# A change to a kernel

A Trainium2 kernel in raw Bass. Each change is traced through the code before it is run; then its result is given, and at the end why.

## The inputs

From the reference program:

~~~python
kernel_name = 'mk_recurrent_d2_jaxref_r8_8d0fa4'
~~~

The reference program's inputs, by name, type and shape:

~~~text
L0_attn_x: float32 [16, 256, 128]
L0_attn_Wq: float32 [128, 128]
L0_attn_Wk: float32 [128, 128]
L0_attn_Wv: float32 [128, 128]
L0_attn_Wf1: float32 [128, 16]
L0_attn_Wf2: float32 [16, 128]
L0_attn_Wbeta: float32 [128, 8]
L0_attn_Wog1: float32 [128, 16]
L0_attn_Wog2: float32 [16, 128]
L0_attn_norm_w: float32 [128]
L0_attn_Wo: float32 [128, 128]
L0_ffn_gate_w: float32 [64, 128]
L0_ffn_gate_bias: float32 [64]
L0_ffn_We_gate: float32 [64, 128, 64]
L0_ffn_We_up: float32 [64, 128, 64]
L0_ffn_We_down: float32 [64, 64, 128]
L0_ffn_Ws_gate: float32 [128, 64]
L0_ffn_Ws_up: float32 [128, 64]
L0_ffn_Ws_down: float32 [64, 128]
L1_attn_wq: float32 [128, 32]
L1_attn_bq: float32 [32]
L1_attn_wqc: float32 [32, 0]
L1_attn_bqc: float32 [0]
L1_attn_wqr: float32 [128, 128]
L1_attn_bqr: float32 [128]
L1_attn_wkv: float32 [128, 32]
L1_attn_bkv: float32 [32]
L1_attn_wkr: float32 [128, 128]
L1_attn_bkr: float32 [128]
L1_attn_wkc: float32 [32, 0]
L1_attn_bkc: float32 [0]
L1_attn_wv: float32 [32, 128]
L1_attn_bv: float32 [128]
L1_attn_wo: float32 [128, 128]
L1_attn_bo: float32 [128]
L1_ffn_gate: float32 [128, 16]
L1_ffn_W1: float32 [16, 128, 256]
L1_ffn_b1: float32 [16, 256]
L1_ffn_W2: float32 [16, 256, 128]
L1_ffn_b2: float32 [16, 128]
~~~

## The kernel

This version passes the check below. Parts that the changes do not touch are left out, as marked.

~~~python
from contextlib import ExitStack
import numpy as np
import concourse.bass as bass
from concourse import mybir
F32 = mybir.dt.float32
F32R = mybir.dt.float32r
BF16 = mybir.dt.bfloat16
ALU = mybir.AluOpType
ACT = mybir.ActivationFunctionType
AX = mybir.AxisListType
P = 128
B, N, D = 16, 256, 128
TP = 32
NT = N // TP
TOK = B * TP
NS = TOK // P
BS = P // TP
LN_EPS = 1e-5
H0, HD0 = 8, 16
# ... lines 20 to 26 left out
E0, F0, K0, G0, TG0 = 64, 64, 8, 8, 4
EG0 = E0 // G0
PAIRS = E0 // 2
ROUTE_SCALE = 2.5
NEG = -1e30
SLOTS = 3 * PAIRS + 2
STEPS = 9
H1, HD1, DC1 = 16, 8, 32
E1, F1, K1 = 16, 256, 3
class Count:
    def __init__(self, tile, per_tile):
        self.base, self.per_tile, self.n = tile * per_tile, per_tile, 0
    def next(self, k=1):
        self.n += k
# ... lines 41 to 47 stand in the diff
            return ctx.enter_context(nc.sbuf_tensor(name, shape, dt))
        ident = sb("ident", [P, P])
        onehot = sb("onehot", [P, E0])
        tri = sb("tri", [P, G0 * G0])
        bias64 = sb("bias64", [P, E0])
        eps = sb("eps", [P, 2])
        carrier = sb("carrier", [P, 1])
        wf1 = sb("wf1", [P, 2, HD0])
        wf1T = sb("wf1T", [HD0, 2, P])
        wf2 = sb("wf2", [HD0, 2, D])
        wbeta = sb("wbeta", [P, H0])
# ... lines 59 to 67 stand in the diff
        xn = sb("xn", [P, NS, D])
        stat = sb("stat", [P, 2, NS])
        xt_hi, xt_lo = ([sb(f"xt_{part}{i}", [P, TOK], F32R) for i in range(2)] for part in ("hi", "lo"))
        zs = sb("zs", [P, NS, ZW])
        biased = sb("biased", [P, NS, E0])
        top_of_group = sb("top_of_group", [P, NS * G0, 8])
        mine = sb("mine", [P, NS, G0])
        cmp_gt = sb("cmp_gt", [P, NS, G0, G0])
        masked = sb("masked", [P, NS, E0])
        top8 = sb("top8", [P, NS, 8])
        replaced = sb("replaced", [P, NS, E0])
# ... lines 79 to 88 stand in the diff
        g_out = zs[:, 1, 0:TOK].rearrange("p (s c) -> p s c", s=NS)
        zr = [sb(f"zr{i}", [P, TP, ZR]) for i in range(2)]
        prod = sb("prod", [P, TP, HD0])
        raws = sb("raws", [P, TP, 4, HD0])
        sums = sb("sums", [P, TP, 4])
        coef = sb("coef", [P, 6, TP])
        q_k = [sb(f"q_k{i}", [P, TP]) for i in range(2)]
        ynorm = sb("ynorm", [P, TP])
        products = sb("products", [P, 4, HD0, HD0])
        part = sb("part", [P, HD0, HD0])
        wp = products[:, :, :, :].rearrange("p a b c -> p (a b c)")[:, 0:ZW].rearrange("p (h c) -> p h c", h=H0)
        w3 = [sb(f"w3_{i}", [P, TP, HD0]) for i in range(2)]
        yo = sb("yo", [P, TP, HD0])
        rs = ctx.enter_context(nc.psum_tensor("rs", [P, 4, HD0, HD0], F32))
# ... lines 103 to 109 left out
        s_x = sem("x_loaded")
# ... lines 111 to 145 left out
        s_dn = sem("moe_hidden_used")
# ... lines 147 to 151 left out
        s_gst = sem("gate_stored")
# ... lines 153 to 164 left out
        s_yst = sem("y_stored")
# ... lines 166 to 174 left out
        UNITS = len(UNITS_AT)
# ... lines 176 to 184 left out
        CH = 16
# ... lines 186 to 188 left out
        def _(sp):
            xr = d["L0_attn_x"].rearrange("(s b) (t n) d -> t b n s d", b=BS, n=TP)
            def load_x(t):
                for b in range(BS):
                    src = xr[bass.ds(t, 1), b].rearrange("o n s d -> (o n) s d")
                    sp.dma_start(x_sb[TP * b:TP * (b + 1), :, :], src).then_inc(s_x, 16)
            load_x(0)
            sp.dma_start(ident[:, :], d["c_ident"]).then_inc(s_small, 16)
            sp.dma_start(onehot[:, :], d["c_onehot"]).then_inc(s_small, 16)
            sp.dma_start(tri[:, :], d["c_tri"].rearrange("(o c) -> o c", o=1).to_broadcast([P, G0 * G0])).then_inc(s_small, 16)
            sp.dma_start(bias64[:, :], d["L0_ffn_gate_bias"].rearrange("(o c) -> o c", o=1).to_broadcast([P, E0])).then_inc(s_small, 16)
# ... lines 200 to 204 left out
            for at, name in ((ZQ, "L0_attn_Wq"), (ZK, "L0_attn_Wk"), (ZV, "L0_attn_Wv")):
                sp.dma_start(wp[:, :, at:at + HD0], d[name].rearrange("i (h c) -> i h c", h=H0)).then_inc(s_small, 16)
            sp.dma_start(wbeta[:, :], d["L0_attn_Wbeta"]).then_inc(s_small, 16)
            names = ("L0_ffn_We_gate", "L0_ffn_We_up")
            def load_chunk(k):
# ... lines 210 to 212 left out
                dst = stages[k % 3]
                if w < 2:
                    src = d[names[w]][c * CH:(c + 1) * CH].rearrange("e i f -> i e f")
                    sp.dma_start(dst[:, 0:CH * F0].rearrange("p (e f) -> p e f", e=CH), src).then_inc(s_stage[k % 3], 16)
                else:
                    sp.dma_start(dst[:, 0:F0], d["L0_ffn_Ws_gate"]).then_inc(s_stage[k % 3], 16)
                    sp.dma_start(dst[:, F0:2 * F0], d["L0_ffn_Ws_up"]).then_inc(s_stage[k % 3], 16)
            for k in range(3):
                load_chunk(k)
            def pass_z(t, par, later):
                for s in range(NS):
# ... lines 224 to 226 left out
                    for b in range(BS):
                        if later and (s, b) == (0, 1):
                            sp.wait_ge(s_po, (t - 1) * POST)
                        sp.dma_start(z_dram[bass.ds(t, 1), s, b].rearrange("o h n c -> (o n) h c"),
                                     zs[TP * b:TP * (b + 1), s, :].rearrange("p (h c) -> p h c", h=H0)).then_inc(s_zst, 16)
                sp.wait_ge(s_zst, (t + 1) * (16 * NS * BS))
                sp.dma_start(zr[par][:, :, 0:ZC], z_dram[bass.ds(t, 1)].rearrange("o s b h n c -> (o s b h) n c")).then_inc(s_zld, 16)
            def store_gate(t):
                sp.wait_ge(s_g, t + 1)
                sp.dma_start(g_dram[bass.ds(t, 1)].rearrange("o s p c -> (o p) s c"), g_out).then_inc(s_gst, 16)
            def store_y(t):
                sp.wait_ge(s_yo, t + 1)
                sp.dma_start(y_dram[bass.ds(t, 1)].rearrange("o q n c -> (o q) n c"), yo[:, :, :]).then_inc(s_yst, 16)
# ... lines 240 to 242 left out
            sp.dma_start(wd[:, 0:PAIRS, :], d["L0_ffn_We_down"].rearrange("(p a) f n -> (a f) p n", a=2)).then_inc(s_wd, 16)
            sp.dma_start(wd[0:F0, PAIRS, :], d["L0_ffn_Ws_down"]).then_inc(s_wd, 16)
            sp.wait_ge(s_xc, 1)
            load_x(1)
            def tile(t, par, first, ahead, load):
# ... lines 248 to 251 left out
                if not ahead:
                    store_gate(t - 1)
                if load:
                    sp.wait_ge(s_xc, t + 2)
                    load_x(t + 2)
            tile(0, 0, True, True, True)
            with sp.Fori(0, NT // 2 - 2) as i:
                tile(i * 2 + 1, 1, False, True, True)
                tile(i * 2 + 2, 0, False, True, True)
# ... lines 261 to 268 stand in the diff
        def _(pool):
            pool.memset(eps[:, 0:1], LN_EPS).then_inc(s_eps, 1)
            pool.memset(eps[:, 1:2], RNN_EPS).then_inc(s_eps, 1)
            def products(t, par):
                q, k, f = (field(par, at) for at in (ZQ, ZK, ZF))
# ... lines 274 to 301 left out
            def gated(t, par):
                pool.wait_ge(s_yst, t * 16)
                pool.tensor_tensor(yo[:, :, :], field(par, VAL), wide(q_k[par][:, :], HD0), ALU.mult).then_inc(s_po, 1)
                pool.wait_ge(s_st, (t + 1) * (STEPS * TP))
# ... lines 306 to 314 left out
            for k, (w, c) in enumerate(chunks):
# ... lines 316 to 321 left out
                for m, (hi, lo, at, n, off) in enumerate(parts):
                    src = stages[k % 3][:, off:off + n]
                    pool.tensor_scalar(hi[:, at:at + n], src, 1.0, 1.0, ALU.mult, ALU.mult).then_inc(s_hi_tmp, 1)
                    pool.wait_ge(s_hi_tmp, k + 1 + m)
                    pool.tensor_tensor(lo[:, at:at + n], src, hi[:, at:at + n].bitcast(F32), ALU.subtract).then_inc(s_split, 1)
            def tile(t, par, first, ahead):
                for p in range(PAIRS + 1):
# ... lines 329 to 338 left out
                    if p < PAIRS:
                        if p > 0 or not first:
                            pool.wait_ge(s_h, t * (PAIRS + 1) + p)
                        pool.tensor_tensor(hid1[:, :], g, u, ALU.mult).then_inc(s_h1, 1)
                        pool.wait_ge(s_h1, t * PAIRS + (p + 1))
                        if p >= 2 or not first:
                            pool.wait_ge(s_dn, t * (PAIRS + 1) + (p - 1))
                        pool.tensor_tensor(hid[:, (p + par) % 2, :], hid1[:, :], c, ALU.mult).then_inc(s_h, 1)
                    else:
                        pool.wait_ge(s_dn, t * (PAIRS + 1) + (p - 1))
                        pool.tensor_tensor(hid[0:F0, (p + par) % 2, :], g[0:F0], u[0:F0], ALU.mult).then_inc(s_h, 1)
            tile(0, 0, True, True)
            with pool.Fori(0, NT // 2 - 1) as i:
# ... lines 352 to 357 stand in the diff
        def _(act):
            act.wait_ge(s_eps, 2)
            act.wait_ge(s_small, SMALL * 16)
            act.activation(wp[:, :, ZB], wbeta[:, :], ACT.Copy).then_inc(s_w12, 1)
            act.wait_ge(s_w1t_ps, 1)
            act.activation(wf1T[:, :, :], pb[0:HD0, 0, 0:2 * P].rearrange("p (a b) -> p a b", a=2), ACT.Copy).then_inc(s_w1t, 1)
            act.wait_ge(s_w12_ps, 1)
            for a, at in ((0, ZF), (1, ZG)):
                act.activation(wp[:, :, at:at + HD0], pb[:, 2, D * a:D * (a + 1)].rearrange("p (h c) -> p h c", h=H0),
                               ACT.Copy).then_inc(s_w12, 1)
            def norm(t):
# ... lines 369 to 371 left out
                act.activation(stat[:, 1, :], stat[:, 0, :], ACT.Sqrt, bias=eps[:, 0:1], scale=1.0 / D).then_inc(s_std, 1)
            def project(t, par, k, side):
# ... lines 374 to 379 left out
                if k == 0:
                    act.wait_ge(s_zst, t * (16 * NS * BS))
# ... lines 382 to 387 left out
            def gate_sums(t):
                act.wait_ge(s_dn, (t + 1) * (PAIRS + 1))
                act.wait_ge(s_zst, (t + 2) * (16 * NS * BS))
# ... lines 391 to 406 left out
            def key_norm(t):
                act.wait_ge(s_kk, t + 1)
                act.activation(root, sums[:, :, 0], ACT.Sqrt, bias=eps[:, 1:2]).then_inc(s_kn, 1)
            def out_norm(t):
                act.wait_ge(s_yy, t + 1)
                act.activation(ynorm[:, :], ynorm[:, :], ACT.Sqrt, bias=eps[:, 1:2], scale=1.0 / HD0).then_inc(s_yn, 1)
            def tile(t, par, first, ahead):
                if first:
                    act.wait_ge(s_split, len(chunks) + 1)
                for r in range(SLOTS):
# ... lines 417 to 426 left out
                    if ahead and what == 0 and p in UNITS_AT:
                        if p == UNITS_AT[3]:
                            act.wait_ge(s_gst, t * 16)
# ... lines 430 to 437 left out
                    if what == 0 and (p >= RING or not first):
                        act.wait_ge(s_h, t * (PAIRS + 1) + (p - RING + 1))
                    dst = (act_g, act_u, act_c)[what][0:n, p % RING, :]
                    act.activation(dst, pb[0:n, what, :], ACT.Silu if what == 0 else ACT.Copy).then_inc(s_ev, 1)
# ... lines 442 to 460 left out
        def _(pe):
# ... lines 462 to 475 left out
            def project(t, par, k, side):
                bank = pb[:, side, :]
                hi, lo = xt_hi[par], xt_lo[par]
# ... lines 479 to 504 left out
            def down(t, par, p):
# ... lines 506 to 518 left out
            def experts(t, par, first, ahead):
# ... lines 520 to 524 left out
                for p in range(PAIRS + 1):
# ... lines 526 to 542 left out
                    for what, (w_hi, w_lo) in enumerate(((wg_hi, wg_lo), (wu_hi, wu_lo))):
                        r = 3 * p + what
                        slot_free(r)
                        if p < PAIRS:
                            at = slice(2 * F0 * p, 2 * F0 * (p + 1))
                            last = split3(pb[:, what, :], w_hi[:, at], w_lo[:, at], xt_hi[par][:, :], xt_lo[par][:, :])
                        else:
                            at = slice(E0 * F0, (E0 + 1) * F0)
# ... lines 551 to 583 left out
        def _(dve):
# ... lines 585 to 625 left out
            def route(t, stage):
# ... lines 627 to 694 left out
                elif stage == 27:
                    after(57)
                    dve.tensor_copy(cws[:, :, 0:E0], chosen).then_inc(s_rt, 1)
                else:
                    after(58)
                    dve.tensor_tensor(cws[:, :, E0:2 * E0], chosen, cws[:, :, 0:E0].bitcast(F32), ALU.subtract).then_inc(s_cws, 1)
# ... lines 701 to 724 left out
            state, x1, x2 = (rs[:, j] for j in range(3))
            r, w1 = rs[:, 3, 0], rs[:, 3, 1]
# ... lines 727 to 739 left out
            def step(t, par, n, first, ahead):
                z = zr[par]
                at = t * (STEPS * TP) + STEPS * n
                two = lambda a: z[:, n, a:a + 2 * HD0].rearrange("p (j k) -> p j k", j=2).unsqueeze(2).to_broadcast([P, 2, HD0, HD0])
                row = lambda a: z[:, n:n + 1, a:a + HD0].to_broadcast([P, HD0, HD0])
# ... lines 745 to 747 left out
                dve.wait_ge(s_st, at)
                dve.tensor_tensor(products[:, 2:4], two(ZG), twice, ALU.mult).then_inc(s_st, 1)
                dve.tensor_tensor(products[:, 0:2], two(ZF), twice, ALU.mult).then_inc(s_st, 1)
                dve.wait_ge(s_st, at + 1)
                dve.tensor_reduce(rs[:, 3, 0:2], products[:, 2:4], AX.X, ALU.add).then_inc(s_st, 1)
                dve.wait_ge(s_st, at + 2)
                dve.tensor_reduce(w3[par][:, n, :], products[:, 1], AX.X, ALU.add).then_inc(s_st, 1)
                dve.wait_ge(s_st, at + 3)
                dve.tensor_tensor(r, r, z[:, n, VAL:VAL + HD0], ALU.add).then_inc(s_st, 1)
                dve.tensor_tensor(x1, row(ZA), over(w1, HD0), ALU.mult).then_inc(s_st, 1)
                dve.wait_ge(s_st, at + 5)
                dve.tensor_tensor(x2, row(ZK), over(r, HD0), ALU.mult).then_inc(s_st, 1)
                dve.wait_ge(s_st, at + 6)
                dve.tensor_tensor(part[:, :, :], products[:, 0], x1, ALU.add).then_inc(s_st, 1)
                between(t, par, n, 0, first, ahead)
                dve.wait_ge(s_st, at + 8)
                dve.tensor_tensor(state, part[:, :, :], x2, ALU.add).then_inc(s_st, 1)
# ... lines 765 to 780 left out
                coefficients(0, 0, stage)
            tile(0, 0, True, True)
            with dve.Fori(0, NT // 2 - 1) as i:
                tile(i * 2 + 1, 1, False, True)
                tile(i * 2 + 2, 0, False, True)
# ... lines 786 to 830 stand in the diff
        stat = sb("stat", [P, 5, NS])
        xt = [sb(f"xt{i}", [P, 2, TOK], F32R) for i in range(2)]
        rope = sb("rope", [P, 3, TOK])
        logits = sb("logits", [P, NS, E1])
        raw = sb("raw", [P, NS, E1])
# ... lines 836 to 839 left out
        gT = sb("gT", [P, TOK])
        HR = 4
        hid = sb("hid", [P, HR, TOK])
        acc = sb("acc", [P, NS, D])
        qb = [b[:, :].rearrange("p (h n) -> p h n", h=H1) for b in (big0, big1)]
        kr = xt[0][:, :, :].rearrange("p a n -> p (a n)"), wqk[:, :, :, :].rearrange("p a j n -> p (a j n)")
        rep = sb("rep", [P, 4, 4, P], F32R)
# ... lines 847 to 853 stand in the diff
        place = 0
        def carve(pattern, **sizes):
            nonlocal place
            n = int(np.prod(list(sizes.values())))
            place += n
            assert place <= E1 * F1
            return big2[:, place - n:place].rearrange(pattern, **sizes)
        ckv_b = carve("p (o n) -> p o n", o=1, n=N)[:, 0, :]
        VC = P // 4
        vp = [hid[:, 2 * i:2 * i + 2, :].rearrange("p k (h c) -> p k h c", h=H1) for i in range(2)]
        pt = carve("p (a n) -> p a n", a=4, n=3 * N)
        o_raw = rope[:, 0:2, :]
        rec = sb("rec", [P, 2, H1])
        o_tok = carve("p (k c) -> p k c", k=2, c=D)
        oT = carve("p (o n) -> p o n", o=1, n=N)[:, 0, :]
        x2b = xs[:, 0:2, :], xs[:, 2:4, :]
        g1b = gs[:, 0:2, :], gs[:, 2:4, :]
        prodb = ys[:, 0:2, :]
# ... lines 872 to 889 stand in the diff
        s_ln = sem("m_ln_chain")
        s_x2 = sem("m_x2_ready")
        s_x2st = sem("m_x2_stored")
        s_xc, s_sq, s_var, s_std, s_xn = (sem("m_" + n) for n in ("centred", "squared", "variance_summed", "std_ready", "normalised"))
        s_xt_ps, s_xth, s_xtl = sem("m_xT_in_psum"), sem("m_xT_hi_ready"), sem("m_xT_lo_ready")
# ... lines 895 to 944 left out
        UNITS = ["k"] * 2 + ["q_dve", "q_act"] + ["max0"] * 8 + ["max1"] * 8 + ["v", "mT"]
# ... lines 946 to 950 left out
        def read(b, i):
            if BY_ACT[i]:
                return s_ua_act, b * N_ACT + sum(BY_ACT[:i + 1])
            return s_ua_dve, b * N_DVE + (i + 1 - sum(BY_ACT[:i + 1]))
# ... lines 955 to 999 stand in the diff
                r = dst.rearrange("(s b) (t n) d -> t b n s d", b=BS, n=TP)
                for b in range(BS):
                    sp.dma_start(r[bass.ds(t, 1), b].rearrange("o n s d -> (o n) s d"), src[TP * b:TP * (b + 1)]).then_inc(signal, 16)
            def pass_x2(t, more):
                sp.wait_ge(s_x2, t + 1)
                store_tile(x2_dram, xs[:, :, :], t, s_x2st)
                if more:
                    sp.wait_ge(s_x2st, (t + 1) * (16 * BS))
                    sp.wait_ge(s_xc, t + 1)
                    load(t + 1)
            def store_gate(t):
                sp.wait_ge(s_g1, t + 1)
                store_tile(g1_dram, acc[:, :, :], t, s_g1st)
# ... lines 1013 to 1024 left out
            sp.wait_ge(s_x2st, NT * (16 * BS))
            sp.wait_ge(s_g1st, NT * 16 * BS)
# ... lines 1027 to 1032 left out
            def finish(b, par, more):
                sp.wait_ge(s_done, b + 1)
                sp.dma_start(out_dram[bass.ds(b, 1)].rearrange("o (k n) d -> n (o k) d", k=2), outb).then_inc(s_ost, 16)
                if more:
                    load_b(b + 2, par)
            with sp.Fori(0, B // 2 - 1) as i:
                for par in range(2):
                    finish(i * 2 + par, par, True)
            finish(B - 2, 0, False)
            finish(B - 1, 1, False)
# ... lines 1043 to 1052 stand in the diff
            pool.memset(ckvT[DC1:DC1 + 1, :, :], 1.0).then_inc(s_init, 1)
            pool.wait_ge(s_init, 10)
            with pool.Fori(0, NT) as t:
                at = bass.ds(t * TP, TP)
                for j, (hi, lo) in enumerate(((qh, ql), (kh, kl))):
                    pool.wait_ge(s_qkh, t * 2 + (j + 1))
                    pool.tensor_tensor(lo[:, :, at], rope[:, 2 * j, :].rearrange("p (b n) -> p b n", n=TP), hi[:, :, at].bitcast(F32), ALU.subtract).then_inc(s_qkl, 1)
            pool.wait_ge(s_w2o, NT * E1)
            pool.memset(ckv_b, 0.0).then_inc(s_init, 1)
            for i in range(2):
                pool.wait_ge(s_init, 11 + 2 * i)
                pool.memset(vp[i], 0.0).then_inc(s_init, 1)
                pool.wait_ge(s_init, 12 + 2 * i)
                pool.memset(vp[i][:, :, :, HD1:HD1 + 1], 1.0).then_inc(s_init, 1)
        @block.scalar
        def _(act):
            act.wait_ge(s_w, NW * 16)
# ... lines 1070 to 1074 left out
            act.wait_ge(s_init, 9)
            def front(t, par, stage):
# ... lines 1077 to 1082 left out
                elif stage == "sqrt":
                    act.wait_ge(s_var, t + 1)
                    act.activation(stat[:, 3, :], stat[:, 2, :], ACT.Sqrt, bias=eps[:, 0:1], scale=1.0 / D).then_inc(s_std, 1)
# ... lines 1086 to 1091 left out
            def tile(t, par, ahead):
                act.wait_ge(s_kv_ps, t + 1)
                act.wait_ge(s_w1s, 4)
                at = bass.ds(t * TP, TP)
                act.activation(ckvT[0:DC1, :, at], pb[0:DC1, 0, :].rearrange("p (b n) -> p b n", n=TP), ACT.Gelu,
                               bias=cols[0:DC1, 2 * E1 + 3:2 * E1 + 4]).then_inc(s_kv, 1)
                act.wait_ge(s_gT_ps, t + 1)
                act.activation(gT[0:E1, :], pb[0:E1, 1, :], ACT.Copy).then_inc(s_gT, 1)
                act.wait_ge(s_b2, t + 1)
                act.wait_ge(s_g1st, t * (16 * BS))
                act.activation(acc[:, :, :], pb[:, 7, :].rearrange("p (s c) -> p s c", s=NS), ACT.Copy).then_inc(s_acc0, 1)
                for r in range(2 * E1):
                    if r == 2:
                        for j in range(2):
                            act.wait_ge(s_rope_done, t * 2 + (j + 1))
                            act.activation(rope[:, 2 * j, :], rope[:, 2 * j, :], ACT.Gelu).then_inc(s_gelu, 1)
                    if r in (6, 8):
                        j = r // 2 - 3
                        act.wait_ge(s_gelu, t * 2 + (j + 1))
                        act.activation((qh, kh)[j][:, :, at], rope[:, 2 * j, :].rearrange("p (b n) -> p b n", n=TP), ACT.Copy).then_inc(s_qkh, 1)
# ... lines 1112 to 1126 left out
            def a_unit(b, par, i):
                if i == 0:
                    act.activation(ckv_b[0:DC1 + 1, :], ckvT[0:DC1 + 1, bass.ds(b, 1), :].rearrange("p o n -> p (o n)"), ACT.Copy).then_inc(s_ckb, 1)
                if not BY_ACT[i]:
                    return
                src = pb[:, i % 2, :]
                act.wait_ge(s_ua, b * NU + (i + 1))
                if UNITS[i] == "k":
                    act.activation(kr[par][:, 512 * i:512 * (i + 1)], src, ACT.Copy).then_inc(s_ua_act, 1)
# ... lines 1136 to 1145 left out
            def x_unit(b, par, u):
                act.wait_ge(s_st, b * XU + (u + 1))
                act.wait_ge(s_pv, b * (XU // 2) + max(u // 2 - 1, 0))
                at = 512 * (2 + 2 * (u % 2)) + N
# ... lines 1150 to 1177 left out
        def _(pe):
# ... lines 1179 to 1191 left out
            def front(t, par, stage):
                hi, lo = xt[par][:, 0, :], xt[par][:, 1, :]
# ... lines 1194 to 1216 left out
            def tile(t, par, ahead):
                hi, lo = xt[par][:, 0, :], xt[par][:, 1, :]
# ... lines 1219 to 1227 left out
                for e in range(E1 + 1):
                    if ahead and e in PE_AT:
                        front(t + 1, 1 - par, PE_AT[e])
                    if e < E1:
                        for a in range(2):
# ... lines 1233 to 1239 left out
                            at = slice(P * r, P * (r + 1))
# ... lines 1241 to 1263 left out
            def a_unit(b, par, i):
# ... lines 1265 to 1269 left out
                if u == "k" or u[0] == "q":
                    hi, lo, kind = (kh, kl, 2) if u == "k" else (qh, ql, 0)
# ... lines 1272 to 1323 left out
            def o_unit(b, i):
                if i == O_TB:
                    pe.wait_ge(s_raw, b + 1)
                    for g in range(4):
                        for k in range(2):
                            src = o_raw[:, g // 2, N * (g % 2) + P * k:N * (g % 2) + P * (k + 1)]
# ... lines 1330 to 1365 left out
        def _(dve):
            def over(ap, n):
                return ap.unsqueeze(len(ap.shape)).to_broadcast([*ap.shape, n])
            half = D // 2
            dve.wait_ge(s_w, NW * 16)
            dve.wait_ge(s_init, 9)
            for j in range(2):
                w, hi = wproj[:, j, :], wqk_hi[:, 2 * j, :]
                dve.tensor_copy(hi, w).then_inc(s_prep, 1)
                dve.tensor_scalar(wqk_hi[:, 2 * j + 1, 0:half], w[:, half:D], -1.0, None, ALU.mult).then_inc(s_prep, 1)
                dve.tensor_copy(wqk_hi[:, 2 * j + 1, half:D], w[:, 0:half]).then_inc(s_prep, 1)
                dve.wait_ge(s_prep, 6 * j + 3)
                whole = hi.bitcast(F32)
                dve.tensor_tensor(wqk_lo[:, 2 * j, :], w, whole, ALU.subtract).then_inc(s_prep, 1)
                dve.tensor_tensor(wqk_lo[:, 2 * j + 1, 0:half], whole[:, half:D], w[:, half:D], ALU.subtract).then_inc(s_prep, 1)
                dve.tensor_tensor(wqk_lo[:, 2 * j + 1, half:D], w[:, 0:half], whole[:, 0:half], ALU.subtract).then_inc(s_prep, 1)
# ... lines 1382 to 1388 stand in the diff
            dve.memset(mhl[:, :, :].bitcast(F32), 0.0).then_inc(s_mz, 1)
            dve.wait_ge(s_mz, 1)
            dve.wait_ge(s_cols, 2)
            def mix(t, par, stage):
                if stage == 0:
                    dve.wait_ge(s_gld, t * 16 + 16)
                    dve.wait_ge(s_x, (t + 1) * (16 * BS))
                    dve.wait_ge(s_s_ps, t + 1)
                    dve.tensor_tensor(xc[:, :, :], pb[:, 1, :].rearrange("p (s c) -> p s c", s=NS), gs[:, :, :], ALU.mult).then_inc(s_ln, 1)
                    dve.wait_ge(s_ln, t * LN + 1)
                    dve.tensor_tensor(xs[:, :, :], xs[:, :, :], xc[:, :, :], ALU.add).then_inc(s_x2, 1)
                    dve.wait_ge(s_x2, t + 1)
                    dve.tensor_reduce(stat[:, 0, :], xs[:, :, :], AX.X, ALU.add).then_inc(s_ln, 1)
# ... lines 1402 to 1404 left out
                    dve.tensor_tensor(xc[:, :, :], xs[:, :, :], over(stat[:, 1, :], D), ALU.add).then_inc(s_xc, 1)
# ... lines 1406 to 1413 left out
                else:
                    dve.wait_ge(s_xth, t + 1)
                    dve.tensor_tensor(xt[par][:, 1, :], pb[:, 0, :], xt[par][:, 0, :].bitcast(F32), ALU.subtract).then_inc(s_xtl, 1)
            def turn(t):
                dve.wait_ge(s_qkl, t * 2)
                at = bass.ds(t * TP, TP)
                for j in range(2):
                    for m, (bias, table) in enumerate(((cols[:, 2 * E1 + j:2 * E1 + j + 1], cosT), (rcols[:, j:j + 1], sinT))):
# ... lines 1422 to 1424 left out
                        dst = rope[:, (2 * j, 1)[m], :].rearrange("p (b n) -> p b n", n=TP)
# ... lines 1426 to 1429 left out
                    dve.tensor_tensor(rope[:, 2 * j, :], rope[:, 2 * j, :], rope[:, 1, :], ALU.add).then_inc(s_rope_done, 1)
            peak, total = row1[:, 0, :], row1[:, 1, :]
            def centre(t):
# ... lines 1433 to 1436 left out
                dve.tensor_tensor(logits[:, :, :], lg, over(peak, E1), ALU.subtract).then_inc(s_cen, 1)
# ... lines 1438 to 1469 left out
            def selectors(i):
                dst = (rep[:, :, :, :].rearrange("p k g r -> p (k g r)"), esel[:, :, :].rearrange("p h m -> p (h m)"))[i // 2]
                dve.wait_ge(s_rep_ld, 16 * (i + 1))
                dve.tensor_copy(dst[:, STAGED * (i % 2):STAGED * (i % 2 + 1)], rep_stage).then_inc(s_rep, 1)
            def experts(t, par, ahead):
                dve.wait_ge(s_gt, t + 1)
                dve.wait_ge(s_acc0, t + 1)
                for e in range(E1):
# ... lines 1478 to 1484 left out
                    for s in range(NS):
                        sub = slice(P * s, P * (s + 1))
# ... lines 1487 to 1491 left out
                turn(t)
                experts(t, par, ahead)
                if ahead:
                    route(t + 1, 1 - par)
            for stage in range(4):
# ... lines 1497 to 1510 stand in the diff
            tile(NT - 2, 0, True)
            tile(NT - 1, 1, False)
            def a_unit(b, par, i):
                if BY_ACT[i]:
                    return
                src, u = pb[:, i % 2, :], UNITS[i]
                dve.wait_ge(s_ua, b * NU + (i + 1))
                if u == "q_dve":
                    for g in range(2):
                        q = src[:, N * g:N * (g + 1)].unsqueeze(1).to_broadcast([P, 4, N])
                        last = dve.tensor_tensor(qb[par][:, 4 * g:4 * (g + 1), :], q, over(qmask[:, :], N), ALU.mult)
# ... lines 1522 to 1524 left out
                src = src.rearrange("p (h n) -> p h n", h=2)[:, :, 0:P * (k + 1)]
                dve.tensor_reduce(mrow[:, k, 2 * j:2 * j + 2], src, AX.X, ALU.max).then_inc(s_ua_dve, 1)
                if i == NU - 3:
# ... lines 1528 to 1530 left out
                    dve.tensor_tensor(mhl[:, :, H1:2 * H1], mrow[:, :, :], mhl[:, :, 0:H1].bitcast(F32), ALU.subtract).then_inc(s_mhl, 1)
            def o_unit(b, par, n, i):
# ... lines 1533 to 1541 left out
                if i == O_END:
                    dve.wait_ge(s_wo, b + 1)
                    dve.wait_ge(s_g1l[par], n * 16 + 16)
                    dve.tensor_tensor(prodb, pb[:, 7, 0:N].rearrange("p (k c) -> p k c", k=2), g1b[par], ALU.mult).then_inc(s_fin, 1)
# ... lines 1546 to 1560 left out
            both(None, B - 2, None, 0, B // 2 - 1)
            both(None, B - 1, None, 1, B // 2 - 1)
def build(nc, d, out):
    def scratch(name, *shape):
        return nc.dram_tensor(name, shape, F32).ap()
    z = scratch("z_scratch", NT, NS, BS, H0, TP, ZC)
    y = scratch("y_scratch", NT, P, TP, HD0)
    g0 = scratch("g0_scratch", NT, NS, P, D)
    x2 = scratch("x2_scratch", B, N, D)
    g1 = scratch("g1_scratch", B, N, D)
# ... lines 1571 to 1578 stand in the diff
        "c_ident": np.eye(P, dtype=f),
        "c_onehot": np.tile(np.eye(E0, dtype=f), (2, 1)),
        "c_tri": np.tril(np.ones((G0, G0), f), -1).reshape(-1),
        "c_rot": np.roll(np.eye(P, dtype=f), D // 2, axis=1) * np.where(np.arange(P) < D // 2, 1, -1).astype(f)[:, None],
        "c_qmask": np.repeat(np.eye(4, dtype=f), P // 4, axis=0),
        "c_mask": np.where(np.arange(P)[None, :] > np.arange(P)[:, None], f(NEG), f(0)),
    }
    freq = (1.0 / 10000.0 ** (np.arange(0, D, 2, dtype=f) / f(D))).astype(f)
    angle = np.arange(N, dtype=f)[:, None] * freq[None, :]
    angle = np.concatenate([angle, angle], -1)
    c["c_cosT"] = np.ascontiguousarray(np.cos(angle).T)
    c["c_sinT"] = np.ascontiguousarray(np.sin(angle).T)
# ... lines 1591 to 1618 left out
~~~

## The check

Each version is built for the chip and then run in the instruction-level simulator with its race detector on. The run must end, and the outputs must be finite and agree with the reference within bounds. A version can fail by a data race, a semaphore race, a deadlock, NaN or inf, wrong values, a read of memory that it has not written, or a refusal by the build. The simulator fills memory that was never written with NaN and refuses most reads of bytes that still belong to an earlier tile. The race detector takes semaphore waits and drains, with what follows from them, as order. Queue order serves between TensorE's matmuls and transposes, except in the row-tile case below; on another engine it does not order a compute instruction's write after an earlier compute instruction's read, whatever the distance. It also counts as data races, when nothing orders them, two engines on one PSUM bank and 32-partition quadrant, reads included; two matmuls from different row tiles of one tiling mode into one bank and quadrant; and two Pool instructions in which different Q7 cores both read or both write the same 16 partitions, the cores being counted from each operand's start partition. A wait on an engine's compute instruction covers its earlier compute instructions. Most reads of SBUF or PSUM bytes last written under another tensor's name are refused, padding included.

## Change 1, to the kernel above

~~~diff
--- before.py
+++ after.py
@@ -41,7 +41,48 @@
         return self.base + self.n
     def check(self):
         assert self.n == self.per_tile, (self.n, self.per_tile)
-def layer0(nc, d, scratch, sem):
+class Shared:
+    RING = 3
+    def __init__(self, nc, ctx, sem):
+        def sb(name, shape, dt=F32):
+            return ctx.enter_context(nc.sbuf_tensor("shared_" + name, shape, dt))
+        self.wg_hi, self.wg_lo = (sb(name, [P, (E0 + 1) * F0], F32R) for name in ("hi", "lo"))
+        self.wd = sb("down", [P, PAIRS + 1, D])
+        self.rings = sb("rings", [P, 3 * self.RING * TOK])
+        self.place = 0
+        self.ident, self.rot, self.wo0, self.wkv, self.b2, self.wv, self.wo, self.bo, self.mask = (self.carve(P) for _ in range(9))
+        self.rows = self.carve(P)[0:2 * E1 + 4]
+        self.cosT, self.sinT = self.carve(N), self.carve(N)
+        self.wproj = self.carve(2 * D).rearrange("p (j c) -> p j c", j=2)
+        self.xs, self.ys, self.gs = (self.carve(NS * D).rearrange("p (s c) -> p s c", s=NS) for _ in range(3))
+        self.gate, self.qmask = self.carve(E1), self.carve(4)
+        self.w1_hi, self.w1_lo = self.wg_hi[:, 0:E1 * F1], self.wg_lo[:, 0:E1 * F1]
+        self.w1 = self.wd[:, :, :].rearrange("p a n -> p (a n)")[:, 0:E1 * F1]
+        self.s_init = sem("m_constants_set")
+        self.s_w = sem("m_weights_loaded")
+        self.s_w1 = sem("m_w1_loaded")
+        self.s_w1h = sem("m_w1_hi_written")
+        self.s_w1s = sem("m_w1_split")
+        self.s_x = sem("m_x_loaded")
+        self.s_yld = sem("m_y_loaded")
+        self.s_gld = sem("m_gate_loaded")
+    def carve(self, n):
+        self.place += n
+        assert self.place <= 3 * self.RING * TOK
+        return self.rings[:, self.place - n:self.place]
+ZEROED = 5
+def load_tile(sp, d, scratch, area, t):
+    y_dram, g_dram = scratch
+    xr = d["L0_attn_x"].rearrange("(s b) (t n) d -> t b n s d", b=BS, n=TP)
+    for b in range(BS):
+        sp.dma_start(area.xs[TP * b:TP * (b + 1), :, :], xr[bass.ds(t, 1), b].rearrange("o n s d -> (o n) s d")).then_inc(area.s_x, 16)
+    for s in range(NS):
+        for b in range(BS):
+            src = y_dram[bass.ds(t, 1), (s * BS + b) * H0:(s * BS + b + 1) * H0]
+            sp.dma_start(area.ys[TP * b:TP * (b + 1), s, :].rearrange("p (h c) -> p h c", h=H0),
+                         src.rearrange("o h n c -> (o n) h c")).then_inc(area.s_yld, 16)
+    sp.dma_start(area.gs[:, :, :], g_dram[bass.ds(t, 1)].rearrange("o s p c -> (o p) s c")).then_inc(area.s_gld, 16)
+def layer0(nc, d, scratch, sem, area):
     z_dram, y_dram, g_dram = scratch
     with ExitStack() as ctx:
         def sb(name, shape, dt=F32):
@@ -59,9 +100,8 @@
         gate_w = sb("gate_w", [E0, D])
         wp_hi, wp_lo = sb("wp_hi", [P, ZW], F32R), sb("wp_lo", [P, ZW], F32R)
         wr_hi, wr_lo = sb("wr_hi", [P, E0], F32R), sb("wr_lo", [P, E0], F32R)
-        wg_hi, wg_lo = sb("wg_hi", [P, (E0 + 1) * F0], F32R), sb("wg_lo", [P, (E0 + 1) * F0], F32R)
+        wg_hi, wg_lo, wd = area.wg_hi, area.wg_lo, area.wd
         wu_hi, wu_lo = sb("wu_hi", [P, (E0 + 1) * F0], F32R), sb("wu_lo", [P, (E0 + 1) * F0], F32R)
-        wd = sb("wd", [P, PAIRS + 1, D])
         sel = sb("sel", [P, E0, F0], F32R)
         x_sb = sb("x_sb", [P, NS, D])
         xc = sb("xc", [P, NS, D])
@@ -79,10 +119,8 @@
         cw = sb("cw", [P, NS, E0])
         cws = sb("cws", [P, NS, 2 * E0], F32R)
         cwt = sb("cwt", [P, TOK], F32R)
-        RING = 3
-        act_g = sb("act_g", [P, RING, TOK])
-        act_u = sb("act_u", [P, RING, TOK])
-        act_c = sb("act_c", [P, RING, TOK])
+        RING = area.RING
+        act_g, act_u, act_c = (area.rings[:, RING * TOK * i:RING * TOK * (i + 1)].rearrange("p (r t) -> p r t", r=RING) for i in range(3))
         hid1 = sb("hid1", [P, TOK])
         hid = sb("hid", [P, 2, TOK])
         yt = zs[:, 0, 0:TOK]
@@ -261,8 +299,41 @@
             tile(NT - 3, 1, False, True, True)
             tile(NT - 2, 0, False, True, False)
             tile(NT - 1, 1, False, False, False)
+            store_gate(NT - 1)
+            def w(dst, src):
+                sp.dma_start(dst, src).then_inc(area.s_w, 16)
+            row = lambda name: d[name].rearrange("(o c) -> o c", o=1)
+            sp.wait_ge(s_dn, NT * (PAIRS + 1))
+            w1 = area.w1.rearrange("p (e f) -> p e f", e=E1)
+            for i in range(4):
+                at = slice(i * (E1 // 4), (i + 1) * (E1 // 4))
+                sp.dma_start(w1[:, at, :], d["L1_ffn_W1"][at].rearrange("e i f -> i e f")).then_inc(area.s_w1, 16)
+            w(area.ident, d["c_ident"])
+            w(area.rot, d["c_rot"])
+            w(area.qmask, d["c_qmask"])
+            w(area.mask, d["c_mask"])
+            w(area.wo0, d["L0_attn_Wo"])
+            w(area.wproj[:, 0, :], d["L1_attn_wqr"])
+            w(area.wproj[:, 1, :], d["L1_attn_wkr"])
+            w(area.gate, d["L1_ffn_gate"])
+            w(area.wo, d["L1_attn_wo"])
+            w(area.cosT, d["c_cosT"])
+            w(area.sinT, d["c_sinT"])
+            sp.wait_ge(area.s_init, ZEROED)
+            w(area.rows[0:2 * E1, :], d["L1_ffn_b1"].rearrange("e (a p) -> (e a) p", a=2))
+            w(area.rows[2 * E1:2 * E1 + 1, :], row("L1_attn_bqr"))
+            w(area.rows[2 * E1 + 1:2 * E1 + 2, :], row("L1_attn_bkr"))
+            w(area.rows[2 * E1 + 2:2 * E1 + 3, :], row("L0_attn_norm_w"))
+            w(area.rows[2 * E1 + 3:2 * E1 + 4, 0:DC1], row("L1_attn_bkv"))
+            w(area.b2[0:E1, :], d["L1_ffn_b2"])
+            w(area.wv[0:DC1, :], d["L1_attn_wv"])
+            w(area.wv[DC1:DC1 + 1, :], row("L1_attn_bv"))
+            w(area.bo[0:1, :], row("L1_attn_bo"))
+            w(area.wkv[:, 0:DC1], d["L1_attn_wkv"])
+            sp.wait_ge(s_yst, 16)
+            sp.wait_ge(s_gst, 16)
+            load_tile(sp, d, (y_dram, g_dram), area, 0)
             store_y(NT - 1)
-            store_gate(NT - 1)
             sp.wait_ge(s_yst, NT * 16)
             sp.wait_ge(s_gst, NT * 16)
         @block.gpsimd
@@ -352,6 +423,15 @@
                 tile(i * 2 + 1, 1, False, True)
                 tile(i * 2 + 2, 0, False, True)
             tile(NT - 1, 1, False, False)
+            pool.wait_ge(s_dn, NT * (PAIRS + 1))
+            for buffer in (area.rows, area.wkv, area.b2, area.wv, area.bo):
+                pool.memset(buffer, 0.0).then_inc(area.s_init, 1)
+            for i in range(4):
+                at = slice(i * (E1 * F1 // 4), (i + 1) * (E1 * F1 // 4))
+                pool.wait_ge(area.s_w1, 16 * (i + 1))
+                pool.tensor_scalar(area.w1_hi[:, at], area.w1[:, at], 1.0, 1.0, ALU.mult, ALU.mult).then_inc(area.s_w1h, 1)
+                pool.wait_ge(area.s_w1h, i + 1)
+                pool.tensor_tensor(area.w1_lo[:, at], area.w1[:, at], area.w1_hi[:, at].bitcast(F32), ALU.subtract).then_inc(area.s_w1s, 1)
             gated(NT - 1, 1)
             normed(NT - 1)
         @block.scalar
@@ -786,45 +866,33 @@
             tile(NT - 1, 1, False, False)
             out_sums(NT - 1)
             out_norm(NT - 1)
-def layer1(nc, d, scratch, out_dram, sem):
+def layer1(nc, d, scratch, out_dram, sem, area):
     y_dram, g_dram, x2_dram, g1_dram = scratch
     with ExitStack() as ctx:
         def sb(name, shape, dt=F32):
             return ctx.enter_context(nc.sbuf_tensor("l1_" + name, shape, dt))
         NB = B + 1
-        ident = sb("ident", [P, P])
+        ident, rot, rows, wo0, wproj = area.ident, area.rot, area.rows, area.wo0, area.wproj
+        wkv, gate, b2, wv, wo, bo = area.wkv, area.gate, area.b2, area.wv, area.wo, area.bo
+        cosT, sinT, qmask = area.cosT, area.sinT, area.qmask
+        xs, ys, gs = area.xs, area.ys, area.gs
         ident_b, mask_b = sb("ident_b", [P, P], BF16), sb("mask_b", [P, P], BF16)
-        rot = sb("rot", [P, P])
-        rows = sb("rows", [2 * E1 + 4, P])
         cols = sb("cols", [P, 2 * E1 + 4])
         rcols = sb("rcols", [P, 2])
         eps = sb("eps", [P, 2])
         carrier = sb("carrier", [P, 1])
-        wo0 = sb("wo0", [P, D])
-        wproj = sb("wproj", [P, 2, D])
         wqk = sb("wqk", [P, 2, 4, D], F32R)
         wqk_hi, wqk_lo = wqk[:, 0], wqk[:, 1]
-        wkv = sb("wkv", [P, P])
         wkv_hi, wkv_lo = sb("wkv_hi", [P, P], F32R), sb("wkv_lo", [P, P], F32R)
-        gate = sb("gate", [P, E1])
         gate_hi, gate_lo = sb("gate_hi", [P, E1], F32R), sb("gate_lo", [P, E1], F32R)
-        b2 = sb("b2", [P, D])
-        wv = sb("wv", [P, D])
-        wo = sb("wo", [P, D])
-        bo = sb("bo", [P, D])
         ones = sb("ones", [P, P])
-        cosT, sinT = sb("cosT", [P, N]), sb("sinT", [P, N])
-        big0 = sb("big0", [P, E1 * F1], F32R)
-        big1 = sb("big1", [P, E1 * F1], F32R)
+        big0, big1 = area.w1_hi, area.w1_lo
         big2 = sb("big2", [P, E1 * F1])
         w1_hi, w1_lo = big0, big1
         w2 = big2[:, :].rearrange("p (e a n) -> p e a n", e=E1, a=2)
         qh, ql = sb("qh", [P, B, N], F32R), sb("ql", [P, B, N], F32R)
         kh, kl = sb("kh", [P, B, N], F32R), sb("kl", [P, B, N], F32R)
-        ckvT = sb("ckvT", [P, B, N])
-        xs = sb("xs", [P, NS, D])
-        ys = sb("ys", [P, NS, D])
-        gs = sb("gs", [P, NS, D])
+        ckvT = area.w1.rearrange("p (b n) -> p b n", n=N)
         yT = sb("yT", [P, TOK])
         xc = sb("xc", [P, NS, D])
         xn = sb("xn", [P, NS, D])
@@ -847,7 +915,6 @@
         STAGED = 2 * TOK
         rep_stage = rope[:, 0:2, :].rearrange("p a b -> p (a b)")
         esel = sb("esel", [P, H1, P], F32R)
-        qmask = sb("qmask", [P, 4])
         mrow = sb("mrow", [P, 2, H1])
         mhl = sb("mhl", [P, 2, P], F32R)
         mT = [sb(f"mT{i}", [P, N], F32R) for i in range(2)]
@@ -872,18 +939,11 @@
         outb = ys[:, 2:4, :]
         pb = ctx.enter_context(nc.psum_tensor("l1_pb", [P, 8, 512], F32))
         pbf = pb[:, :, :].rearrange("p a b -> p (a b)")
-        s_w = sem("m_weights_loaded")
-        s_w1 = sem("m_w1_loaded")
-        s_w1b = sem("m_w1_second_half_loaded")
+        s_w, s_init, s_w1s, s_x, s_yld, s_gld = area.s_w, area.s_init, area.s_w1s, area.s_x, area.s_yld, area.s_gld
         s_w2 = sem("m_w2_loaded")
-        s_init = sem("m_constants_set")
         s_cols_ps = sem("m_columns_in_psum")
         s_cols = sem("m_columns_ready")
         s_prep = sem("m_weights_split")
-        s_w1s = sem("m_w1_split")
-        s_x = sem("m_x_loaded")
-        s_yld = sem("m_y_loaded")
-        s_gld = sem("m_gate_loaded")
         s_yt_ps = sem("m_yT_in_psum")
         s_yt = sem("m_yT_ready")
         s_s_ps = sem("m_mixed_in_psum")
@@ -955,45 +1015,8 @@
         block = ctx.enter_context(nc.Block())
         @block.sync
         def _(sp):
-            def w(dst, src):
-                sp.dma_start(dst, src).then_inc(s_w, 16)
-            row = lambda name: d[name].rearrange("(o c) -> o c", o=1)
-            w(ident[:, :], d["c_ident"])
-            w(rot[:, :], d["c_rot"])
-            w(qmask[:, :], d["c_qmask"])
-            w(rope[:, 1, 0:P], d["c_mask"])
-            xr = d["L0_attn_x"].rearrange("(s b) (t n) d -> t b n s d", b=BS, n=TP)
             def load(t):
-                for b in range(BS):
-                    sp.dma_start(xs[TP * b:TP * (b + 1), :, :], xr[bass.ds(t, 1), b].rearrange("o n s d -> (o n) s d")).then_inc(s_x, 16)
-                for s in range(NS):
-                    for b in range(BS):
-                        src = y_dram[bass.ds(t, 1), (s * BS + b) * H0:(s * BS + b + 1) * H0]
-                        sp.dma_start(ys[TP * b:TP * (b + 1), s, :].rearrange("p (h c) -> p h c", h=H0),
-                                     src.rearrange("o h n c -> (o n) h c")).then_inc(s_yld, 16)
-                sp.dma_start(gs[:, :, :], g_dram[bass.ds(t, 1)].rearrange("o s p c -> (o p) s c")).then_inc(s_gld, 16)
-            load(0)
-            sp.wait_ge(s_init, 9)
-            w(rows[0:2 * E1, :], d["L1_ffn_b1"].rearrange("e (a p) -> (e a) p", a=2))
-            w(rows[2 * E1:2 * E1 + 1, :], row("L1_attn_bqr"))
-            w(rows[2 * E1 + 1:2 * E1 + 2, :], row("L1_attn_bkr"))
-            w(rows[2 * E1 + 2:2 * E1 + 3, :], row("L0_attn_norm_w"))
-            w(rows[2 * E1 + 3:2 * E1 + 4, 0:DC1], row("L1_attn_bkv"))
-            w(wo0[:, :], d["L0_attn_Wo"])
-            w(wproj[:, 0, :], d["L1_attn_wqr"])
-            w(wproj[:, 1, :], d["L1_attn_wkr"])
-            w(gate[:, :], d["L1_ffn_gate"])
-            w(b2[0:E1, :], d["L1_ffn_b2"])
-            w(wv[0:DC1, :], d["L1_attn_wv"])
-            w(wv[DC1:DC1 + 1, :], row("L1_attn_bv"))
-            w(wo[:, :], d["L1_attn_wo"])
-            w(bo[0:1, :], row("L1_attn_bo"))
-            w(cosT[:, :], d["c_cosT"])
-            w(sinT[:, :], d["c_sinT"])
-            w(wkv[:, 0:DC1], d["L1_attn_wkv"])
-            for half, ready in enumerate((s_w1, s_w1b)):
-                at = slice(half * (E1 // 2), (half + 1) * (E1 // 2))
-                sp.dma_start(ckvT[:, at, :], d["L1_ffn_W1"][at].rearrange("e i f -> i e f")).then_inc(ready, 16)
+                load_tile(sp, d, (y_dram, g_dram), area, t)
             for a in range(2):
                 sp.dma_start(w2[:, :, a, :], d["L1_ffn_W2"].rearrange("e (a f) n -> a f e n", a=2)[a]).then_inc(s_w2, 16)
             def store_tile(dst, src, t, signal):
@@ -1043,10 +1066,9 @@
             sp.wait_ge(s_ost, B * 16)
         @block.gpsimd
         def _(pool):
-            zeroed = rows[:, :], wkv[:, :], b2[:, :], wv[:, :], bo[:, :], ones[:, :], gT[:, :]
-            for i, (buffer, value) in enumerate((*((z, 0.0) for z in zeroed), (eps[:, 0:1], LN_EPS), (ones[0:1, :], 1.0))):
+            for i, (buffer, value) in enumerate(((ones[:, :], 0.0), (gT[:, :], 0.0), (eps[:, 0:1], LN_EPS), (ones[0:1, :], 1.0))):
                 if i:
-                    pool.wait_ge(s_init, i)
+                    pool.wait_ge(s_init, ZEROED + i)
                 pool.memset(buffer, value).then_inc(s_init, 1)
             pool.wait_ge(s_init, 9)
             pool.wait_ge(s_w1s, 4)
@@ -1382,7 +1404,7 @@
             dve.tensor_copy(wkv_hi[:, :], wkv[:, :]).then_inc(s_prep, 1)
             dve.tensor_copy(gate_hi[:, :], gate[:, :]).then_inc(s_prep, 1)
             dve.tensor_copy(ident_b[:, :], ident[:, :]).then_inc(s_prep, 1)
-            dve.tensor_copy(mask_b[:, :], rope[:, 1, 0:P]).then_inc(s_prep, 1)
+            dve.tensor_copy(mask_b[:, :], area.mask).then_inc(s_prep, 1)
             dve.wait_ge(s_prep, 16)
             dve.tensor_tensor(wkv_lo[:, :], wkv[:, :], wkv_hi[:, :].bitcast(F32), ALU.subtract).then_inc(s_prep, 1)
             dve.tensor_tensor(gate_lo[:, :], gate[:, :], gate_hi[:, :].bitcast(F32), ALU.subtract).then_inc(s_prep, 1)
@@ -1497,14 +1519,6 @@
                 mix(0, 0, stage)
             centre(0)
             route(0, 0)
-            for i, ready in enumerate((s_w1, s_w1b)):
-                dve.wait_ge(ready, 16)
-                n = E1 * F1 // 2
-                src = ckvT[:, i * (E1 // 2):(i + 1) * (E1 // 2), :].rearrange("p e f -> p (e f)")
-                at = slice(n * i, n * (i + 1))
-                dve.tensor_copy(w1_hi[:, at], src).then_inc(s_w1s, 1)
-                dve.wait_ge(s_w1s, 2 * i + 1)
-                dve.tensor_tensor(w1_lo[:, at], src, w1_hi[:, at].bitcast(F32), ALU.subtract).then_inc(s_w1s, 1)
             with dve.Fori(0, NT // 2 - 1) as i:
                 tile(i * 2, 0, True)
                 tile(i * 2 + 1, 1, True)
@@ -1571,8 +1585,9 @@
     with ExitStack() as ctx:
         def sem(name):
             return ctx.enter_context(nc.semaphore(name))
-        layer0(nc, d, (z, y, g0), sem)
-        layer1(nc, d, (y, g0, x2, g1), out, sem)
+        area = Shared(nc, ctx, sem)
+        layer0(nc, d, (z, y, g0), sem, area)
+        layer1(nc, d, (y, g0, x2, g1), out, sem, area)
 def constants():
     f = np.float32
     c = {
~~~

### Trace

1. The diff, hunk by hunk:
 - `Shared` allocates the hi/lo, down and rings tensors, carves layer-1 constants from the rings, and owns `s_init`, `s_w`, `s_w1`, `s_w1h`, `s_w1s`, `s_x`, `s_yld`, `s_gld`. `load_tile` takes over layer 1's `load`.
 - Layer 0 takes `wg_hi`, `wg_lo`, `wd` and the three rings from `area`.
 - SP's layer-0 tail moves `store_gate(NT - 1)` ahead of `store_y`, then loads W1 in four DMAs, the weights and tile 0.
 - Pool's layer-0 tail adds five memsets and the W1 split, before `gated(NT - 1, 1)`.
 - Layer 1 drops its own buffers, semaphores, loads, mask staging and VectorE's split. Its memsets shrink to four.
 - `build` makes one `Shared`.

2. Do the carved views fit? The rings hold 3 * 3 * 512 = 4608 words per partition. Nine P carves give 1152, rows makes 1280, the tables 1792, `wproj` 2048, the three tiles 3584, gate and qmask 3604. `w1` needs 16 * 256 = 4096, against 33 * 128 = 4224 in down and 65 * 64 = 4160 in hi and lo. `ckvT` is 16 * 256 = 4096. Everything fits.

3. Is anything in the shared tensors still in use when SP and Pool pass `wait_ge(s_dn, NT * (PAIRS + 1))`? The last `down` needs the last `hid`, and Pool's `s_h` for it follows the reads of `g`, `u`, `c`. The gate matmuls stand earlier on the TensorE queue than the last down, and the PSUM page of the Trainium skill says that matmuls complete in program order. ACT's ring writes precede Pool's reads through `s_ev`. So hi, lo, down and rings are free by then. Each view belongs to the same tensor name in both layers, so no read meets another name's bytes.

4. Are the constants fully written before layer 1 reads them? `rows`, `wkv`, `b2`, `wv`, `bo` are zeroed whole by Pool, and SP waits `area.s_init` for `ZEROED` = 5 before its partial DMAs. Five increments is the whole sum up to that point, with the next `s_init` increment only in layer 1's block. Layer 1 adds four: waits at 6, 7, 8, and 9 in total, which agrees with the unchanged `wait_ge(s_init, 9)`. The last, `ones[0:1, :]`, waits 8, after the memset of `ones`. `ident`, `rot`, `qmask`, `mask`, `wo0`, `wproj`, `gate`, `wo` and the tables are written whole. The `w` calls number 11 + 10 = 21; formerly 4 + 17 = 21, so `NW * 16` still agrees.

5. Does the early `load_tile(..., 0)` read stored data? Y stores are one at a time, since `gated(t)` waits `s_yst` for t * 16 before rewriting `yo`. Gate stores are similarly gated by ACT's `wait_ge(s_gst, t * 16)`. A value of 16 therefore means that tile 0's store is complete. The x, y and gate destinations lie in carved ranges apart from the constants. This closes.

6. Can the tail hang? Pool now waits for `s_w1` before `gated(NT - 1, 1)`. SP issues W1 after `store_gate(NT - 1)` and the `s_dn` wait, and before `store_y(NT - 1)`, so SP itself does not need `yo` of the last tile first. Whether ACT raises the last `s_g` before it waits on the last output norm is in lines left out. No printed line closes a cycle.

7. The W1 split is next. SP runs, with no wait inside the loop:
 `sp.dma_start(w1[:, at, :], ...).then_inc(area.s_w1, 16)` for i = 0..3.
 Pool runs `pool.wait_ge(area.s_w1, 16 * (i + 1))`, then reads `area.w1[:, at]`, 1024 columns per trip. Is the value 16 proof that DMA 0 landed?

8. First trip: Pool waits for 16. All four DMAs may be in flight, 64 increments in total. The DMA page of the Trainium skill states that each DMA's engines finish independently and each posts its own +1, that two in-flight DMAs on one semaphore let a wait for the earlier one be met by the later one's increments, and that stale reads were seen on the chip. Example: DMA 0 has 15 engines done and DMA 1 has one done. The semaphore reads 16, and Pool's `tensor_scalar` reads columns 0..1023 while one share of them has not landed.
 Middle trip, i = 1: 32 may be 15 + 15 + 2. Only the last trip, at 64, needs every increment.

9. Does another line order DMA 0 before DMA 1? Between the four issues there is no SP wait. Pool's `s_w1h` waits order Pool with itself only and hold back nothing on SP. Being on one queue is no help: the same page says completion is not first in, first out per issuing engine. The removed code gave the two W1 halves separate semaphores, `s_w1` and `s_w1b`, each waited at 16, its full count. That protection went with the removed lines. So waits 16, 32 and 48 can each be met by different increments.

10. Remaining places, briefly. `w1_hi` written by Pool and read back waits `s_w1h` for i + 1. Pool's split operands are SBUF, legal for it. `s_w1s` reaches 4, which matches ACT's `wait_ge(s_w1s, 4)` before it writes `ckvT` over W1, and Pool's memset of row `DC1` also follows that wait. Tile loads by `load(t + 1)` keep their waits, with `s_x` totals starting from the same count.

11. Weighing: sizes, ownership, counts and reuse after `s_dn` hold. The gap in step 9 does not depend on one schedule: four increments sources on one semaphore with intermediate waits are there in every run, whichever share lands first. The unordered read of W1 is the consequence of the same ambiguous wait. The forecast is a semaphore race on `m_w1_loaded`, met in layer 0's tail.

Verdict before the run: it fails with a semaphore race (chance of passing: 10 in 100).

### Result

The version failed with a semaphore race.

~~~text
SemaphoreRace: Pool (I-1962) waits for semaphore $102 m_w1_loaded >= 16, which can be met by SP (I-484) (incremented it to 16) and also by SP (I-487) (incremented it to 64): on hardware the wait may pass after either.
~~~

## Trying a fix

Steps 7 to 9 found it: Pool's wait for 16 on `m_w1_loaded` is meant for the first W1 transfer, SP (I-484), yet SP (I-487), the fourth by its 64, may also meet it. A repair must order each transfer after the increments counted before it; SP waits need no further semaphore.

~~~diff
--- before.py
+++ after.py
@@ -308,4 +308,6 @@
             for i in range(4):
                 at = slice(i * (E1 // 4), (i + 1) * (E1 // 4))
+                if i:
+                    sp.wait_ge(area.s_w1, 16 * i)
                 sp.dma_start(w1[:, at, :], d["L1_ffn_W1"][at].rearrange("e i f -> i e f")).then_inc(area.s_w1, 16)
             w(area.ident, d["c_ident"])
~~~

Transfer i now starts only after 16 * i increments, so the values 16, 32, 48 and 64 each prove that every earlier quarter has landed, and Pool's four waits become exact. SP waits only for its own transfers, so no cycle is added, and no count or space total changes. Waits for 16 on `s_yst` and `s_gst` are followed by stores chained to the first. What remains is a fault hidden behind this one, perhaps where left-out lines touch the shared tensors. Chance of passing: 84 in 100.

The patched version passed the check.

The run confirms the cure in the simulator; the patched version was not run on a chip. The patch adds more order than needed, giving up the overlap among the four loads and holding the weight loads behind the first three. "A repair must order each transfer" is too strong: a semaphore per load, or one wait for 64, also removes the ambiguity. "are followed by stores chained to the first" is wrong: only `store_y(NT - 1)` follows those waits; the other stores precede them, and both chains rest in part on left-out lines.

## Why change 1 failed

The deciding rule is on the DMA page of the Trainium skill: the engines of a DMA finish independently, so while two DMAs in flight share one semaphore, the later one's increments can fill a wait meant for the earlier. The page reports stale reads on trn2 from this pattern, so a chip could be harmed. Before the change, `s_w1` and `s_w1b`, one per half and each waited at 16, protected these reads.

The trace in hindsight. Steps 7 to 9 decided it, and the result confirms them.

Step 11 is right that the gap "does not depend on one schedule": the ambiguous wait is in every run, though a stale read needs a later load's increments to fill the count.

For the gate, step 5's "A value of 16 therefore means that tile 0's store is complete" is not shown by printed lines alone: ACT's `act.wait_ge(s_gst, t * 16)` is printed, but the writes it guards are left out. For y, the raising of `s_yo`, which lets each store start, is left out as well. The patched version keeps `sp.wait_ge(s_gst, 16)`, and the check found no fault in it.

Steps 3 and 6 also rested on left-out lines: the `down` body, part of the gate-matmul code, Pool's waits on `s_ev`, and the raising of `s_g`. The patched version settles the hang doubt of step 6 for the simulator.

To carry over. When one DMA load is cut into several with no wait between them and a consumer waits per piece, check that each piece in flight has its own semaphore; rising thresholds below the total on a shared one do not identify which piece landed.
